# Start-up rework of the gated convolution pair: first-weight loads, staging of image 0, and the order of ScalarE's opening instructions

A Trainium2 kernel in raw Bass, reviewed for correctness before it was run.

## The reference

~~~python
import numpy as np
import jax
import jax.numpy as jnp
def _softmax(x, axis=-1):
    return jax.nn.softmax(x, axis=axis)
def _gelu(x):
    return jax.nn.gelu(x, approximate=True)
def _silu(x):
    return jax.nn.silu(x)
def _sigmoid(x):
    return jax.nn.sigmoid(x)
def _layernorm(x, axis=-1, eps=1e-05):
    m = jnp.mean(x, axis=axis, keepdims=True)
    v = jnp.var(x, axis=axis, keepdims=True)
    return (x - m) / jnp.sqrt(v + eps)
def _scatter_add(tgt, idx, src, axis=0):
    return tgt.at[idx].add(src)
def _segment_sum(src, seg, n):
    return jax.ops.segment_sum(src, seg, n)
kernel_name = 'mk_conv_seq_d1_conv_nchw256_r4_849ad8'
def setup_inputs(seed: int=0):
    np.random.seed(seed)
    _w = jnp.asarray
    def _rec_inputs():
        import jax
        import jax.numpy as jnp
        _gk = jax.random.key(seed)
        x = -0.0003957 + 1 * jax.random.normal(jax.random.fold_in(_gk, 1), (16, 64, 56, 56), jnp.float32)
        return x
    x = _rec_inputs()
    def _L0_conv_setup():
        import jax, jax.numpy as jnp
        import numpy as np
        EPS = 1e-05
        CG_GROUPS = 4
        CG_ALPHA = 2.0
        def conv3x3(x, w, stride=1):
            return jax.lax.conv_general_dilated(x, w, window_strides=(stride, stride), padding=((1, 1), (1, 1)), dimension_numbers=('NCHW', 'OIHW', 'NCHW'))
        def qconv_cg(x, w, theta):
            cin = x.shape[1]
            base = cin // CG_GROUPS
            yp = conv3x3(x[:, :base], w[:, :base])
            yr = conv3x3(x[:, base:], w[:, base:])
            d = jax.nn.sigmoid(CG_ALPHA * (yp - theta[None, :, None, None]))
            return yp + d * yr
        def bn(x, gamma, beta, mean, var):
            inv = gamma * jax.lax.rsqrt(var + EPS)
            return x * inv[None, :, None, None] + (beta - mean * inv)[None, :, None, None]
        key = jax.random.key(seed)
        k0, k1, k2 = jax.random.split(key, 3)
        C = 64
        x = jax.random.normal(k0, (16, C, 56, 56), jnp.float32)
        scale = 1.0 / np.sqrt(C * 9)
        w_a = jax.random.normal(k1, (C, C, 3, 3), jnp.float32) * scale
        w_b = jax.random.normal(k2, (C, C, 3, 3), jnp.float32) * scale
        z = jnp.zeros((C,), jnp.float32)
        o = jnp.ones((C,), jnp.float32)
        return dict(x=x, w_a=w_a, theta_a=z, gamma_a=o, beta_a=z, mean_a=z, var_a=o, w_b=w_b, theta_b=z, gamma_b=o, beta_b=z, mean_b=z, var_b=o)
    _L0_conv_all = _L0_conv_setup()
    _L0_conv_in = {k: v for k, v in _L0_conv_all.items() if k in ('w_a', 'theta_a', 'gamma_a', 'beta_a', 'mean_a', 'var_a', 'w_b', 'theta_b', 'gamma_b', 'beta_b', 'mean_b', 'var_b')}
    del _L0_conv_all
    return {'x': x, 'L0_conv_w_a': _L0_conv_in['w_a'], 'L0_conv_theta_a': _L0_conv_in['theta_a'], 'L0_conv_gamma_a': _L0_conv_in['gamma_a'], 'L0_conv_beta_a': _L0_conv_in['beta_a'], 'L0_conv_mean_a': _L0_conv_in['mean_a'], 'L0_conv_var_a': _L0_conv_in['var_a'], 'L0_conv_w_b': _L0_conv_in['w_b'], 'L0_conv_theta_b': _L0_conv_in['theta_b'], 'L0_conv_gamma_b': _L0_conv_in['gamma_b'], 'L0_conv_beta_b': _L0_conv_in['beta_b'], 'L0_conv_mean_b': _L0_conv_in['mean_b'], 'L0_conv_var_b': _L0_conv_in['var_b']}
def reference(x, L0_conv_w_a, L0_conv_theta_a, L0_conv_gamma_a, L0_conv_beta_a, L0_conv_mean_a, L0_conv_var_a, L0_conv_w_b, L0_conv_theta_b, L0_conv_gamma_b, L0_conv_beta_b, L0_conv_mean_b, L0_conv_var_b):
    import jax
    import jax.numpy as jnp
    def _L0_conv_ref(x, w_a, theta_a, gamma_a, beta_a, mean_a, var_a, w_b, theta_b, gamma_b, beta_b, mean_b, var_b):
        import jax, jax.numpy as jnp
        import numpy as np
        EPS = 1e-05
        CG_GROUPS = 4
        CG_ALPHA = 2.0
        def conv3x3(x, w, stride=1):
            return jax.lax.conv_general_dilated(x, w, window_strides=(stride, stride), padding=((1, 1), (1, 1)), dimension_numbers=('NCHW', 'OIHW', 'NCHW'))
        def qconv_cg(x, w, theta):
            cin = x.shape[1]
            base = cin // CG_GROUPS
            yp = conv3x3(x[:, :base], w[:, :base])
            yr = conv3x3(x[:, base:], w[:, base:])
            d = jax.nn.sigmoid(CG_ALPHA * (yp - theta[None, :, None, None]))
            return yp + d * yr
        def bn(x, gamma, beta, mean, var):
            inv = gamma * jax.lax.rsqrt(var + EPS)
            return x * inv[None, :, None, None] + (beta - mean * inv)[None, :, None, None]
        h = jax.nn.relu(bn(qconv_cg(x, w_a, theta_a), gamma_a, beta_a, mean_a, var_a))
        h = bn(qconv_cg(h, w_b, theta_b), gamma_b, beta_b, mean_b, var_b)
        return jax.nn.relu(x + h)
    def _gn(v, G=32, eps=1e-05):
        B_, C_, H_, W_ = v.shape
        g = v.reshape(B_, G, C_ // G, H_, W_)
        m = jnp.mean(g, axis=(2, 3, 4), keepdims=True)
        s = jnp.var(g, axis=(2, 3, 4), keepdims=True)
        return ((g - m) / jnp.sqrt(s + eps)).reshape(v.shape)
    def _ln_c(v, eps=1e-06):
        m = jnp.mean(v, axis=1, keepdims=True)
        s = jnp.var(v, axis=1, keepdims=True)
        return (v - m) / jnp.sqrt(s + eps)
    def _ln_t(v, eps=1e-05):
        m = jnp.mean(v, axis=-1, keepdims=True)
        s = jnp.var(v, axis=-1, keepdims=True)
        return (v - m) / jnp.sqrt(s + eps)
    def _to_tokens(v):
        B_, C_, H_, W_ = v.shape
        return v.reshape(B_, C_, H_ * W_).transpose(0, 2, 1)
    def _from_tokens(t, like):
        B_, C_, H_, W_ = like.shape
        return t.transpose(0, 2, 1).reshape(B_, C_, H_, W_)
    x = _L0_conv_ref(x, L0_conv_w_a, L0_conv_theta_a, L0_conv_gamma_a, L0_conv_beta_a, L0_conv_mean_a, L0_conv_var_a, L0_conv_w_b, L0_conv_theta_b, L0_conv_gamma_b, L0_conv_beta_b, L0_conv_mean_b, L0_conv_var_b)
    return x
_drawn_inputs = setup_inputs
def setup_inputs(seed=0):
    import zlib
    import numpy as np
    out = dict(_drawn_inputs(seed))
    spreads = {'L0_conv_theta_a': (0.0, 0.428),
     'L0_conv_gamma_a': (1.0, 0.2),
     'L0_conv_beta_a': (0.0, 0.1),
     'L0_conv_mean_a': (0.0, 0.1),
     'L0_conv_var_a': (1.0, 0.2),
     'L0_conv_theta_b': (0.0, 0.352),
     'L0_conv_gamma_b': (1.0, 0.2),
     'L0_conv_beta_b': (0.0, 0.1),
     'L0_conv_mean_b': (0.0, 0.1),
     'L0_conv_var_b': (1.0, 0.2)}
    factors = {}
    for name, (base, spread) in spreads.items():
        noise = np.random.default_rng([zlib.crc32(name.encode()), seed]).standard_normal(out[name].shape)
        drawn = base * np.exp(spread * noise) if base else spread * noise
        out[name] = jnp.asarray(drawn.astype(out[name].dtype))
    for name, factor in factors.items():
        out[name] = (out[name] * factor).astype(out[name].dtype)
    return out
~~~

## The kernel before

This version passed the check below.

~~~python
from contextlib import ExitStack
import concourse.bass as bass
from concourse import mybir
ALU = mybir.AluOpType
ACT = mybir.ActivationFunctionType
F32 = mybir.dt.float32
F32R = mybir.dt.float32r
P = 128
EPS = 1e-5
ALPHA = 2.0
GROUPS = 4
TAPS = 3
BANK = 512
GR = 16
ROWS = 2 * GR
BLK, BLK_B = 8, 9
SHORT, SHORT_PAIRS = 7, 2
YR_BANKS, YP_BANKS = 5, 3
TURNS = ((0, 1, 2, 3), (0, 3, 2, 1), (1, 0, 3, 2), (2, 1, 0, 3))
ROUND = len(TURNS)
OFFSET = (2, 0, 6, 12)
EARLY = 3
WARM, BRIDGE = 10, 4
WARM_BANK = 4
XH_IMGS, X_IMGS, H_IMGS, MIX, Z_RING, OUT_RING = 4, 5, 4, 4, 4, 4
MARGIN = 8
SOON = 4
def gated_conv_pair_kernel(nc, x, w_a, theta_a, gamma_a, beta_a, mean_a, var_a,
                           w_b, theta_b, gamma_b, beta_b, mean_b, var_b, out):
    B, C, H, W = x.shape
    assert C == GROUPS * GR and GROUPS * ROWS == P and B % 2 == 0
    SLOTS = H // 2
    XS = SLOTS + 1
    PITCH = W + 1
    HALF = BLK // 2
    HRING = H_IMGS * SLOTS
    EDGE = BLK
    assert BLK_B * PITCH - 1 <= BANK and SLOTS == 3 * BLK + HALF == 3 * BLK_B + 1 and B % EDGE == 0
    a_slots = []
    for pair in range(B // 2):
        size = SHORT if pair < SHORT_PAIRS else BLK
        for img in (2 * pair, 2 * pair + 1):
            a_slots += [[(img, t, size)] for t in range(0, SLOTS - size + 1, size)]
        if SLOTS % size:
            assert SLOTS % size == HALF
            a_slots.append([(2 * pair, SLOTS - HALF, HALF), (2 * pair + 1, SLOTS - HALF, HALF)])
    NA = len(a_slots)
    a_of = {(img, t): n for n, parts in enumerate(a_slots) for img, first, k in parts
            for t in range(first, first + k)}
    NB, NE = 3 * B, B // EDGE
    second = []
    for img in range(B):
        second += [("b", 3 * img + r) for r in range(3)]
        if img == EDGE:
            second.append(("e", 0))
    second[-4:] = [second[-3], second[-2], second[-4], second[-1], ("e", 1)]
    def b_slots(n):
        return n // 3, 1 + n % 3 * BLK_B, BLK_B
    def a_needed(blk):
        kind, n = blk
        if kind == "e":
            return a_of[(n + 1) * EDGE - 1, SLOTS - 1] + 1
        img, s0, k = b_slots(n)
        return max(a_of[img, t] for t in range(s0 - 1, s0 + k)) + 1
    order, place = [], {}
    for n in range(NA + len(second)):
        na = sum(kind == "a" for kind, m in order)
        nb = len(order) - na
        ready = nb < len(second) and na >= a_needed(second[nb]) and place["a", a_needed(second[nb]) - 1] + MARGIN <= n
        blk = second[nb] if na == NA or ready and order[-1][0] == "a" else ("a", na)
        place[blk] = n
        order.append(blk)
    TOTAL = len(order)
    assert TOTAL % ROUND == 0
    AHEAD = sum(kind == "a" for kind, n in order[:2 * ROUND])
    def turn(g, b):
        return TURNS[g].index(b % ROUND)
    def visited(g, visit):
        return visit // ROUND * ROUND + TURNS[g][visit % ROUND]
    def visits(g, b):
        return b // ROUND * ROUND + turn(g, b) + 1
    def bank_groups(b):
        return sorted(range(1, GROUPS), key=lambda g: turn(g, b) * 18 + OFFSET[g])
    def group_before(g, b):
        if g == 0 or g == bank_groups(b)[0]:
            return None
        return bank_groups(b)[bank_groups(b).index(g) - 1]
    def slots_of(blk):
        kind, n = blk
        return BLK_B if kind == "b" else EDGE if kind == "e" else sum(k for img, t, k in a_slots[n])
    def leading(blk):
        return 1 - slots_of(blk) % 2
    second_of = {blk: n for n, blk in enumerate(second)}
    def residual_done(img):
        return second_of["b", 3 * img + 2] + 1
    IN_BANK = (TOTAL - 3, TOTAL - 2)
    BY_TWO = len(second) - 2
    edge_sources = [n for n, parts in enumerate(a_slots) if parts[0][1] == 0 or parts[0][1] + parts[0][2] == SLOTS]
    chunks = []
    for parts in a_slots:
        img, t, k = parts[0]
        last = XS if t + k + HALF >= SLOTS else t + k + 1
        chunks.append((img, t + 1 if t else 0, last) if len(parts) == 1 else None)
    def chunks_needed(n):
        return sum(c is not None for c in chunks[:n + 1])
    with ExitStack() as ctx:
        def sb(name, shape, dt=F32):
            return ctx.enter_context(nc.sbuf_tensor(name, shape, dt))
        def sem(name):
            return ctx.enter_context(nc.semaphore(name))
        x32 = sb("x32", [P, X_IMGS * XS, W])
        x_hi = sb("x_hi", [P, XH_IMGS, 1 + XS * PITCH + 1], F32R)
        x_lo = sb("x_lo", [P, XH_IMGS, 1 + XS * PITCH + 1], F32R)
        h_hi = sb("h_hi", [P, 1 + HRING * PITCH + 1], F32R)
        h_lo = sb("h_lo", [P, 1 + HRING * PITCH + 1], F32R)
        mix = sb("mix", [P, MIX, BLK_B * W])
        z = sb("z", [P, Z_RING, BLK * W])
        rows_out = sb("rows_out", [P, OUT_RING, BLK_B * W])
        EDGE_COLS = 1 + EDGE * PITCH + 1
        x_edge = sb("x_edge", [P, EDGE * W])
        HALF_NAT = GR * TAPS * TAPS
        natural = sb("natural", [P, 5, HALF_NAT])
        w_t = sb("w_t", [P, 2 * TAPS, P])
        e_hi = sb("e_hi", [P, 2, EDGE_COLS], F32R)
        e_lo = sb("e_lo", [P, 2, EDGE_COLS], F32R)
        w_hi = [sb(f"w_hi{k}", [P, 2 * TAPS, P], F32R) for k in range(2)]
        w_lo = [sb(f"w_lo{k}", [P, 2 * TAPS, P], F32R) for k in range(2)]
        w_edge_hi = sb("w_edge_hi", [P, 2 * TAPS, P], F32R)
        w_edge_lo = sb("w_edge_lo", [P, 2 * TAPS, P], F32R)
        ident = sb("ident", [C, C])
        prm_rows = sb("prm_rows", [10, C])
        prm_dup = sb("prm_dup", [10, C, 2])
        prm = sb("prm", [P, 2, 5])
        veps = sb("veps", [P, 2])
        rvar = sb("rvar", [P, 2])
        rstd0 = sb("rstd0", [P, 2])
        sq = sb("sq", [P, 2])
        corr = sb("corr", [P, 2])
        rstd = sb("rstd", [P, 2])
        inv = sb("inv", [P, 2])
        mi = sb("mi", [P, 2])
        shift = sb("shift", [P, 2])
        gate_bias = sb("gate_bias", [P, 2])
        probe = sb("probe", [P, 2])
        psum_flat = ctx.enter_context(nc.psum_tensor("acc", [P, 8 * BANK], F32))
        psum = psum_flat[:].rearrange("p (b n) -> p b n", n=BANK)
        w_landed = [sem(f"w_landed{c}") for c in "ab"]
        prm_landed = sem("prm_landed")
        ident_ready = sem("ident_ready")
        wzeros_ready = sem("wzeros_ready")
        wt_ready = [sem(f"wt_ready{c}") for c in "ab"]
        w_landed_pool = sem("w_landed_pool")
        wtap_ready = sem("wtap_ready")
        whi_ready = sem("whi_ready")
        wlo_ready = sem("wlo_ready")
        prmdup_ready = sem("prmdup_ready")
        prmT_ready = sem("prmT_ready")
        rvar_ready = sem("rvar_ready")
        rstd0_ready = sem("rstd0_ready")
        prm_chain = sem("prm_chain")
        consts_ready = sem("consts_ready")
        xpads_zero = sem("xpads_zero")
        xcols_zero = sem("xcols_zero")
        probe_zero = sem("probe_zero")
        zlast_ready = sem("zlast_ready")
        hpads_zero = sem("hpads_zero")
        x_first = [sem(f"x_first{n}") for n in range(2)]
        x_second = sem("x_second")
        x_landed = [sem(f"x_landed{n}") for n in range(X_IMGS)]
        xhi0_ready = sem("xhi0_ready")
        xhi_ready = sem("xhi_ready")
        xlo_ready = sem("xlo_ready")
        visit_done = [sem(f"visit_done{g}") for g in range(GROUPS)]
        gate_ready = sem("gate_ready")
        gated_ready = sem("gated_ready")
        za_ready = sem("za_ready")
        zb_ready = sem("zb_ready")
        summed_ready = sem("summed_ready")
        hhi_ready = sem("hhi_ready")
        hlo_ready = sem("hlo_ready")
        out_ready = sem("out_ready")
        last_ready = sem("last_ready")
        out_stored = [sem(f"out_stored{n}") for n in range(OUT_RING)]
        wedge_zero = sem("wedge_zero")
        wedge_ready = sem("wedge_ready")
        ecols_zero = sem("ecols_zero")
        edges_ready = sem("edges_ready")
        x_edge_landed = [sem(f"x_edge_landed{n}") for n in range(NE)]
        def slots(tile, t, k):
            return tile[:, 1 + t * PITCH:1 + (t + k) * PITCH].rearrange("p (s w) -> p s w", w=PITCH)
        def rows_of(bank, blk):
            first, k = bank * BANK, slots_of(blk)
            if leading(blk):
                at = psum_flat[:, first:first + k * PITCH]
            elif bank:
                at = psum_flat[:, first - 1:first - 1 + k * PITCH]
            else:
                return psum_flat[:, 0:k * PITCH].rearrange("p (s w) -> p s w", w=PITCH)[:, :, :W]
            return at.rearrange("p (s w) -> p s w", w=PITCH)[:, :, 1:]
        def filter_rows(zeros_first, r, dx):
            three = zeros_first.rearrange("o (z i a b) -> o i z a b", z=3, a=TAPS, b=TAPS)
            if r == 0:
                return three[:, :, 0:2, 0, dx]
            if r == TAPS:
                return three[:, :, 1:3, TAPS - 1, dx]
            return three[:, :, 1, r - 1:r + 1, dx]
        def yr_rows(b):
            return rows_of(b % YR_BANKS, order[b])
        def yp_rows(b):
            return rows_of(YR_BANKS + b % YP_BANKS, order[b])
        def mixed(b):
            return mix[:, b % MIX, 0:slots_of(order[b]) * W]
        def mix_rows(b):
            return mixed(b).rearrange("p (s w) -> p s w", w=W)
        def z_of(n):
            return z[:, n % Z_RING, 0:slots_of(("a", n)) * W]
        z_last = z[:, NA % Z_RING, 0:EDGE * W]
        def out_of(m):
            return rows_out[:, m % OUT_RING, 0:slots_of(second[m]) * W]
        def in_middle(tile, n):
            parts = a_slots[n]
            img, s, k = parts[0]
            t = (img % H_IMGS) * SLOTS + s
            if len(parts) == 1:
                return slots(tile, t, k)[:, :, 1:1 + W]
            pair = slots(tile, (img % H_IMGS) * SLOTS, 2 * SLOTS).rearrange("p (i s) w -> p i s w", i=2)
            return pair[:, :, s:s + k, 1:1 + W]
        def as_block(tile, n):
            if len(a_slots[n]) == 1:
                return tile.rearrange("p (s w) -> p s w", w=W)
            return tile.rearrange("p (i s w) -> p i s w", i=2, w=W)
        def x_chunk(n):
            img, s0, s1 = chunks[n]
            t = (img % X_IMGS) * XS
            return x32[:, t + s0:t + s1, :]
        def split_chunk(tile, n):
            img, s0, s1 = chunks[n]
            return slots(tile[:, img % XH_IMGS], s0, s1 - s0)[:, :, 1:1 + W]
        def edges_kept(eng, n):
            img, t, k = a_slots[n][0]
            img += len(a_slots[n]) - 1
            if n in edge_sources and img >= H_IMGS:
                kept = a_of[img - H_IMGS, t if t == 0 else SLOTS - 1]
                eng.wait_ge(edges_ready, 2 * (edge_sources.index(kept) + 1))
        def load_w(eng, w, g, done):
            eng.dma_start(natural[g * ROWS:(g + 1) * ROWS, 1:4:2],
                          w.rearrange("(h o) (g i) a b -> g o h (i a b)", h=2, g=GROUPS)[g]).then_inc(done, 16)
        block = ctx.enter_context(nc.Block())
        x_rows = x.rearrange("b c (s q) w -> b q c s w", q=2)
        out_rows = out.rearrange("b c (s q) w -> b q c s w", q=2)
        def rows_at(tile, slot0, dram, img, q, s0, s1):
            if q == 0:
                lo, hi, back = max(s0, 1), s1, 1
            else:
                lo, hi, back = s0, min(s1, SLOTS), 0
            return tile[q:P:2, slot0 + lo:slot0 + hi, :], dram[img, 1 - q, :, lo - back:hi - back, :]
        def load_x(eng, img, s0, s1, done, parities=(0, 1)):
            for q in parities:
                to, src = rows_at(x32, (img % X_IMGS) * XS, x_rows, img, q, s0, s1)
                eng.dma_start(to, src).then_inc(done, 16)
        def store_half(eng, m, q):
            kind, n = second[m]
            if kind == "e":
                to = out[n * EDGE:(n + 1) * EDGE, :, 0 if q else H - 1].rearrange("b c w -> c b w")
            else:
                img, s0, k = b_slots(n)
                to = out_rows[img, 1 - q, :, s0 - 1 + q:s0 - 1 + q + k]
            eng.dma_start(to, rows_out[q:P:2, m % OUT_RING, 0:slots_of(second[m]) * W].rearrange(
                "p (s w) -> p s w", w=W)).then_inc(out_stored[m % OUT_RING], 16)
        @block.sync
        def _(sp):
            def store(m):
                if m == len(second) - 1:
                    sp.wait_ge(last_ready, 1)
                else:
                    sp.wait_ge(out_ready, m + 1)
                for q in range(1 if m >= BY_TWO else 2):
                    store_half(sp, m, q)
            def load_x_edge(n):
                for q, row in ((0, H - 1), (1, 0)):
                    sp.dma_start(x_edge[q:P:2].rearrange("p (b w) -> p b w", w=W),
                                 x[n * EDGE:(n + 1) * EDGE, :, row].rearrange("b c w -> c b w")
                                 ).then_inc(x_edge_landed[n], 16)
            load_w(sp, w_a, 0, w_landed[0])
            sp.wait_ge(xpads_zero, 1)
            load_x(sp, 0, 0, SHORT + 1, x_first[0], (0,))
            load_x(sp, 0, SHORT + 1, 2 * SHORT + 1, x_second, (0,))
            load_x(sp, 0, 2 * SHORT + 1, XS, x_landed[0])
            sp.wait_ge(xpads_zero, 2)
            load_x(sp, 1, 0, SHORT + 1, x_first[1])
            load_x(sp, 1, SHORT + 1, XS, x_landed[1])
            sp.wait_ge(wt_ready[0], 2)
            for g in range(GROUPS):
                load_w(sp, w_b, g, w_landed[1])
            load_x(sp, 2, 0, XS, x_landed[2])
            for img in range(3, X_IMGS):
                sp.wait_ge(visit_done[1], 2 * img)
                load_x(sp, img, 0, XS, x_landed[img])
            load_x_edge(0)
            for m, (kind, n) in enumerate(second):
                if kind == "b" and n % 3 == 0 and 0 < n and n // 3 - 1 + X_IMGS < B:
                    img = n // 3 - 1
                    sp.wait_ge(zb_ready, residual_done(img))
                    load_x(sp, img + X_IMGS, 0, XS, x_landed[img % X_IMGS])
                if kind == "b" and n == 3 * EDGE + 6:
                    sp.wait_ge(zb_ready, second_of["e", 0] + 1)
                    load_x_edge(1)
                store(m)
            for n in range(OUT_RING):
                sp.wait_ge(out_stored[n], 32 * len(range(n, len(second), OUT_RING)))
        @block.gpsimd
        def _(pool):
            for g in (2, 3):
                load_w(pool, w_a, g, w_landed_pool)
            nc.gpsimd.memset(ident[:], 0.0).then_inc(ident_ready, 1)
            pool.wait_ge(ident_ready, 1)
            nc.gpsimd.affine_select(out=ident[:], in_=ident[:], compare_op=ALU.not_equal, fill=1.0,
                                    base=0, pattern=[[-1, C]], channel_multiplier=1
                                    ).then_inc(ident_ready, 1)
            rows = [theta_a, gamma_a, beta_a, mean_a, var_a, theta_b, gamma_b, beta_b, mean_b, var_b]
            for n, v in enumerate(rows):
                pool.dma_start(prm_rows[n:n + 1, :], v.rearrange("(a c) -> a c", a=1)
                               ).then_inc(prm_landed, 16)
            for t in (h_hi, h_lo):
                nc.gpsimd.memset(t[:, 0:1].bitcast(F32), 0.0)
                nc.gpsimd.memset(t[:, 1::PITCH].bitcast(F32), 0.0).then_inc(hpads_zero, 2)
            for n, t in enumerate((w_edge_hi, w_edge_lo)):
                nc.gpsimd.memset(t[:].bitcast(F32), 0.0).then_inc(wedge_zero, 1)
                pool.wait_ge(wedge_zero, n + 1)
                pool.wait_ge((whi_ready, wlo_ready)[n], 4)
                for c in range(2):
                    nc.gpsimd.tensor_copy(t[:, c * TAPS:(c + 1) * TAPS, c:P:2],
                                          (w_hi[1], w_lo[1])[n][:, c * TAPS:(c + 1) * TAPS, c:P:2]
                                          ).then_inc(wedge_ready, 1)
            for t in (e_hi, e_lo):
                nc.gpsimd.memset(t[:].bitcast(F32), 0.0).then_inc(ecols_zero, 1)
            pool.wait_ge(ecols_zero, 2)
            for n in edge_sources:
                img, s, k = a_slots[n][0]
                if img == EDGE and s == 0:
                    for g in range(GROUPS):
                        pool.wait_ge(visit_done[g], visits(g, place["e", 0]))
                pair = len(a_slots[n])
                for tile, h, ready in ((e_hi, h_hi, hhi_ready), (e_lo, h_lo, hlo_ready)):
                    pool.wait_ge(ready, (n + 1) * (2 if tile is e_lo else 1))
                    at, to = (SLOTS - 1, tile[:, 0]) if s else (0, tile[:, 1])
                    src = slots(h, (img % H_IMGS) * SLOTS, pair * SLOTS).rearrange("p (i s) w -> p i s w", i=pair)
                    nc.gpsimd.tensor_copy(slots(to, img % EDGE, pair), src[:, :, at]).then_inc(edges_ready, 1)
            m = len(second) - 1
            pool.wait_ge(za_ready, NA + 1)
            pool.wait_ge(x_edge_landed[NE - 1], 32)
            pool.wait_ge(out_stored[m % OUT_RING], 32 * (m // OUT_RING))
            nc.gpsimd.tensor_tensor(out_of(m), z_last, x_edge[:, :], ALU.add).then_inc(zlast_ready, 1)
        @block.tensor
        def _(pe):
            def zeros(n):
                return nc.const_aps.tensor(0.0, (P, n), F32).bitcast(F32R)
            def zeros_product(n):
                return pe.matmul(psum[:, WARM_BANK, 0:n], zeros(P), zeros(n), start=True, stop=True)
            for n in range(WARM):
                zeros_product(BANK)
            for n in range(BRIDGE):
                zeros_product(P)
            def moving(blk, part, c, dx, g):
                kind, n = blk
                rows = slice(g * ROWS, (g + 1) * ROWS)
                back = 1 - leading(blk)
                if kind == "a":
                    tile = (x_hi, x_lo)[part]
                    parts = a_slots[n]
                    img, s, k = parts[0]
                    at = back + (s + c) * PITCH + dx
                    if len(parts) == 1:
                        return tile[rows, img % XH_IMGS, at:at + k * PITCH - back]
                    return tile[rows, img % XH_IMGS:img % XH_IMGS + 2, at:at + k * PITCH]
                if kind == "e":
                    return (e_hi, e_lo)[part][rows, c, dx:dx + EDGE * PITCH]
                img, s, k = b_slots(n)
                at = back + ((img % H_IMGS) * SLOTS + s - 1 + c) * PITCH + dx
                return (h_hi, h_lo)[part][rows, at:at + k * PITCH - back]
            def sums(bank, blk):
                kind, n = blk
                to = psum[:, bank, 0:slots_of(blk) * PITCH - 1 + leading(blk)]
                if kind == "a" and len(a_slots[n]) == 2:
                    return to.rearrange("p (i w) -> p i w", i=2)
                return to
            UNITS = 2 * TAPS * 3
            SPARE = SHORT * PITCH - 1
            def unit(g, b, u):
                kind, n = blk = order[b]
                hi, lo = {"a": (w_hi[0], w_lo[0]), "b": (w_hi[1], w_lo[1]), "e": (w_edge_hi, w_edge_lo)}[kind]
                kind3, tap = divmod(u, 2 * TAPS)
                part, w = ((0, hi), (0, lo), (1, hi))[kind3]
                c, dx = divmod(tap, TAPS)
                bank = YR_BANKS + b % YP_BANKS if g == 0 else b % YR_BANKS
                alone = g == 0
                return pe.matmul(sums(bank, blk), w[g * ROWS:(g + 1) * ROWS, tap],
                                 moving(blk, part, c, dx, g),
                                 start=(u == 0 and (alone or g == bank_groups(b)[0])),
                                 stop=(u == UNITS - 1 and (alone or g == bank_groups(b)[-1])))
            def begins(g, visit):
                return UNITS * visit + (0 if g == 0 and visit < EARLY else OFFSET[g])
            steps = {}
            for g in (1, 2, 3, 0):
                for visit in range(TOTAL):
                    for u in range(UNITS):
                        steps.setdefault(begins(g, visit) + u, []).append((g, visit, u))
            second_begun = []
            for step in sorted(steps):
                if step == 24:
                    pe.wait_ge(ident_ready, 2)
                    pe.wait_ge(prmdup_ready, 2)
                    pe.transpose(psum[:, 7, 0:10], prm_dup[:].rearrange("n c q -> n (c q)"),
                                 ident[0:10, 0:10]).then_inc(prmT_ready, 1)
                for g in (2, 3):
                    if step < OFFSET[g]:
                        if step == 0:
                            pe.wait_ge(xhi0_ready, 1)
                            pe.wait_ge(wtap_ready, 1)
                        pe.matmul(psum[:, g - 1, 0:SPARE], w_hi[0][g * ROWS:(g + 1) * ROWS, 0],
                                  x_hi[g * ROWS:(g + 1) * ROWS, 0, 1:1 + SPARE], start=True, stop=True)
                for g, visit, u in steps[step]:
                    b = visited(g, visit)
                    kind, n = blk = order[b]
                    if u == 0 and g == bank_groups(b)[0]:
                        if kind == "a":
                            if n == 0:
                                pe.wait_ge(xhi0_ready, 1)
                                pe.wait_ge(wtap_ready, 1)
                            else:
                                pe.wait_ge(xhi_ready, chunks_needed(n) - 1)
                        else:
                            pe.wait_ge(hhi_ready, a_needed((kind, n)))
                            if (kind, n) == ("b", 0):
                                pe.wait_ge(hpads_zero, 4)
                            if kind == "e":
                                pe.wait_ge(edges_ready, 2 * (edge_sources.index(a_needed(blk) - 1) + 1))
                                pe.wait_ge(wedge_ready, 4)
                        if b >= YR_BANKS:
                            pe.wait_ge(gated_ready, b - YR_BANKS + 1)
                    if b == 0 and g == 1 and u == 1:
                        pe.wait_ge(whi_ready, 1)
                    if b == 0 and g == 1 and u == TAPS:
                        pe.wait_ge(whi_ready, 2)
                    if b == 0 and g == 1 and u in (2 * TAPS, 3 * TAPS):
                        pe.wait_ge(wlo_ready, u // TAPS - 1)
                    if u == 4 * TAPS and g == bank_groups(b)[0]:
                        if kind == "a":
                            pe.wait_ge(xlo_ready, chunks_needed(n))
                        else:
                            pe.wait_ge(hlo_ready, 2 * a_needed((kind, n)))
                    if u == 0 and group_before(g, b):
                        pe.wait_ge(visit_done[group_before(g, b)], visits(group_before(g, b), b))
                    if g == 0 and u == 0 and b >= YP_BANKS:
                        pe.wait_ge(gate_ready, b - YP_BANKS + 1)
                        was, m = order[b - YP_BANKS]
                        if was == "a":
                            pe.wait_ge(za_ready, m + 1)
                        else:
                            pe.wait_ge(zb_ready, second_of[was, m] + 1)
                    if g == 0 and u == 0 and b == 2:
                        pe.wait_ge(rvar_ready, 1)
                    if kind == "b" and not second_begun:
                        second_begun.append(b)
                        pe.wait_ge(whi_ready, 4)
                        pe.wait_ge(wlo_ready, 4)
                    mm = unit(g, b, u)
                    if u == UNITS - 1:
                        mm.then_inc(visit_done[g], 1)
        @block.scalar
        def _(act):
            def weights_hi(k, taps):
                return nc.scalar.activation(w_hi[k][:, taps], w_t[:, taps], ACT.Copy)
            def second_weights_hi(c):
                act.wait_ge(wt_ready[1], 2)
                weights_hi(1, slice(c * TAPS, (c + 1) * TAPS)).then_inc(whi_ready, 1)
            def split_hi(n):
                if chunks[n] is None:
                    return
                img, s0, s1 = chunks[n]
                if img == 1 and s0 == 0:
                    act.wait_ge(x_first[1], 32)
                elif img == 0 and s0 == SHORT + 1:
                    act.wait_ge(x_second, 32)
                elif s0 == (2 * SHORT + 1, SHORT + 1, 0)[min(img, 2)]:
                    act.wait_ge(x_landed[img % X_IMGS], 32 * (img // X_IMGS + 1))
                nc.scalar.activation(split_chunk(x_hi, n), x_chunk(n), ACT.Copy).then_inc(xhi_ready, 1)
            load_w(nc.scalar, w_a, 1, w_landed[0])
            act.wait_ge(xpads_zero, 1)
            load_x(nc.scalar, 0, 0, SHORT + 1, x_first[0], (1,))
            load_x(nc.scalar, 0, SHORT + 1, 2 * SHORT + 1, x_second, (1,))
            act.wait_ge(xcols_zero, 1)
            act.wait_ge(x_first[0], 32)
            nc.scalar.activation(split_chunk(x_hi, 0), x_chunk(0), ACT.Copy).then_inc(xhi0_ready, 1)
            act.wait_ge(wt_ready[0], 1)
            weights_hi(0, slice(0, 1)).then_inc(wtap_ready, 1)
            weights_hi(0, slice(1, TAPS)).then_inc(whi_ready, 1)
            act.wait_ge(wt_ready[0], 2)
            weights_hi(0, slice(TAPS, 2 * TAPS)).then_inc(whi_ready, 1)
            for n in range(1, SOON):
                split_hi(n)
            act.wait_ge(probe_zero, 1)
            nc.scalar.activation(probe[:, 0:1], probe[:, 0:1], ACT.Sqrt)
            act.wait_ge(rvar_ready, 2)
            nc.scalar.activation(rstd0[:], rvar[:], ACT.Sqrt).then_inc(rstd0_ready, 1)
            nc.scalar.activation(probe[:, 1:2], probe[:, 1:2], ACT.Sigmoid)
            for n in range(SOON, AHEAD - 2):
                split_hi(n)
            act.wait_ge(consts_ready, 1)
            def gate(b):
                kind, n = order[b]
                k = 0 if kind == "a" else 1
                act.wait_ge(visit_done[0], visits(0, b))
                if b >= MIX:
                    was, m = order[b - MIX]
                    if was == "a":
                        act.wait_ge(hlo_ready, 2 * (m + 1))
                    else:
                        act.wait_ge(summed_ready, b - MIX + 1)
                nc.scalar.activation(mix_rows(b), yp_rows(b), ACT.Sigmoid, scale=ALPHA,
                                     bias=gate_bias[:, k:k + 1]).then_inc(gate_ready, 1)
                if kind == "a":
                    if n >= Z_RING:
                        act.wait_ge(summed_ready, place["a", n - Z_RING] + 1)
                    nc.scalar.activation(z_of(n).rearrange("p (s w) -> p s w", w=W), yp_rows(b), ACT.Identity,
                                         scale=inv[:, 0:1], bias=shift[:, 0:1]).then_inc(za_ready, 1)
                elif b == TOTAL - 1:
                    nc.scalar.activation(z_last.rearrange("p (s w) -> p s w", w=W), yp_rows(b), ACT.Identity,
                                         scale=inv[:, 1:2], bias=shift[:, 1:2]).then_inc(za_ready, 1)
            def finish(b):
                kind, n = order[b]
                act.wait_ge(summed_ready, b + 1)
                if kind == "a":
                    if n == 0:
                        act.wait_ge(hpads_zero, 4)
                    edges_kept(act, n)
                    nc.scalar.activation(in_middle(h_hi, n), as_block(mixed(b), n), ACT.Relu
                                         ).then_inc(hhi_ready, 1)
                    return
                m = second_of[kind, n]
                nc.scalar.activation(out_of(m), out_of(m), ACT.Relu, bias=shift[:, 1:2]).then_inc(out_ready, 1)
                if m >= BY_TWO:
                    act.wait_ge(out_ready, m + 1)
                    store_half(nc.scalar, m, 1)
            def split_ahead(first):
                for kind, n in order[first:first + ROUND]:
                    if kind == "a":
                        split_hi(n)
            for c in range(2):
                gate(c)
                split_hi(AHEAD - 2 + c)
            for first in range(0, TOTAL, ROUND):
                late = first + ROUND == TOTAL
                for b in range(first if first else 2, first + ROUND - late):
                    gate(b)
                if late:
                    finish(first)
                    gate(TOTAL - 1)
                if first == 0:
                    for c in range(2):
                        second_weights_hi(c)
                for b in range(first + late, first + ROUND - late):
                    finish(b)
                split_ahead(first + 2 * ROUND)
            act.wait_ge(last_ready, 1)
            store_half(nc.scalar, len(second) - 1, 1)
        @block.vector
        def _(dve):
            def zero_x_pads(lo, hi):
                pads = x32[:, lo * XS:hi * XS].rearrange("p (i s) w -> p i s w", s=XS)
                nc.vector.memset(pads[:, :, 0:XS:XS - 1, :], 0.0).then_inc(xpads_zero, 1)
            zero_x_pads(0, 1)
            nc.vector.memset(natural[:, 0:5:2], 0.0).then_inc(wzeros_ready, 1)
            zero_x_pads(1, X_IMGS)
            for t in (x_hi, x_lo):
                nc.vector.memset(t[:, :, 0].bitcast(F32), 0.0)
                last = nc.vector.memset(t[:, :, 1::PITCH].bitcast(F32), 0.0)
            last.then_inc(xcols_zero, 1)
            nc.vector.memset(probe[:], 0.0).then_inc(probe_zero, 1)
            def transposed(k, c):
                for mq in range(2):
                    for h in range(2):
                        rows = filter_rows(natural[:, 2 * h:2 * h + 3].rearrange("p z n -> p (z n)"),
                                           2 * c - mq + 1, slice(0, TAPS))
                        to = w_t[:, c * TAPS:(c + 1) * TAPS].rearrange("p t (o q) -> p t o q", q=2)
                        last = nc.vector.transpose(to[:, :, h * ROWS:(h + 1) * ROWS, mq],
                                                   rows.rearrange("p i q b -> p b i q"))
                last.then_inc(wt_ready[k], 1)
            def weights_lo(k, c):
                taps = slice(c * TAPS, (c + 1) * TAPS)
                nc.vector.tensor_tensor(w_lo[k][:, taps], w_t[:, taps], w_hi[k][:, taps].bitcast(F32),
                                        ALU.subtract).then_inc(wlo_ready, 1)
            def first_weights():
                dve.wait_ge(w_landed[0], 32)
                dve.wait_ge(w_landed_pool, 32)
                dve.wait_ge(wzeros_ready, 1)
                for c in range(2):
                    transposed(0, c)
                for c in range(2):
                    dve.wait_ge(whi_ready, c + 1)
                    weights_lo(0, c)
            def second_weights():
                dve.wait_ge(w_landed[1], 16 * GROUPS)
                for c in range(2):
                    transposed(1, c)
            def second_weights_lo(c):
                dve.wait_ge(whi_ready, 3 + c)
                weights_lo(1, c)
            chain = [0]
            def link(ins):
                chain[0] += 1
                ins.then_inc(prm_chain, 1)
                dve.wait_ge(prm_chain, chain[0])
            def batch_norms():
                dve.wait_ge(prmT_ready, 1)
                nc.vector.tensor_copy(prm[:].rearrange("p k n -> p (k n)"), psum[:, 7, 0:10]
                                      ).then_inc(rvar_ready, 1)
                dve.wait_ge(rvar_ready, 1)
                theta, gamma, beta, mean, var = (prm[:, :, n] for n in range(5))
                link(nc.vector.tensor_scalar(veps[:], var, EPS, None, ALU.add))
                nc.vector.reciprocal(rvar[:], veps[:]).then_inc(rvar_ready, 1)
                dve.wait_ge(rstd0_ready, 1)
                link(nc.vector.tensor_tensor(sq[:], rstd0[:], rstd0[:], ALU.mult))
                link(nc.vector.tensor_tensor(corr[:], sq[:], veps[:], ALU.mult))
                link(nc.vector.tensor_scalar(corr[:], corr[:], -0.5, 1.5, ALU.mult, ALU.add))
                link(nc.vector.tensor_tensor(rstd[:], rstd0[:], corr[:], ALU.mult))
                link(nc.vector.tensor_tensor(inv[:], gamma, rstd[:], ALU.mult))
                link(nc.vector.tensor_tensor(mi[:], mean, inv[:], ALU.mult))
                link(nc.vector.tensor_tensor(shift[:], beta, mi[:], ALU.subtract))
                nc.vector.tensor_scalar(gate_bias[:], theta, -ALPHA, None, ALU.mult
                                        ).then_inc(consts_ready, 1)
            def split_lo(n):
                if chunks[n] is None:
                    return
                if n:
                    dve.wait_ge(xhi_ready, chunks_needed(n) - 1)
                else:
                    dve.wait_ge(xhi0_ready, 1)
                nc.vector.tensor_tensor(split_chunk(x_lo, n), x_chunk(n), split_chunk(x_hi, n).bitcast(F32),
                                        ALU.subtract).then_inc(xlo_ready, 1)
            first_weights()
            for n in range(SOON):
                split_lo(n)
            dve.wait_ge(prm_landed, 160)
            for q in range(2):
                nc.vector.tensor_copy(prm_dup[:, :, q], prm_rows[:]).then_inc(prmdup_ready, 1)
            batch_norms()
            for n in range(SOON, AHEAD - 2):
                split_lo(n)
            for c in range(2):
                split_lo(AHEAD - 2 + c)
            second_weights()
            def gated(b):
                dve.wait_ge(gate_ready, b + 1)
                last = bank_groups(b)[-1]
                dve.wait_ge(visit_done[last], visits(last, b))
                nc.vector.tensor_tensor(mix_rows(b), mix_rows(b), yr_rows(b), ALU.mult).then_inc(gated_ready, 1)
            def row_free(m):
                if m >= OUT_RING:
                    dve.wait_ge(out_stored[m % OUT_RING], 32 * (m // OUT_RING))
            def out_rows_of(m):
                return out_of(m).rearrange("p (s w) -> p s w", w=W)
            def with_input(b):
                kind, n = order[b]
                if kind == "a" or b == TOTAL - 1:
                    return
                m = second_of[kind, n]
                dve.wait_ge(gate_ready, b + 1)
                if b not in IN_BANK:
                    row_free(m)
                if kind == "e":
                    dve.wait_ge(x_edge_landed[n], 32)
                    was = x_edge.rearrange("p (s w) -> p s w", w=W)
                else:
                    img, s, k = b_slots(n)
                    t = (img % X_IMGS) * XS + s
                    was = x32[:, t:t + k, :]
                to = yp_rows(b) if b in IN_BANK else out_rows_of(m)
                nc.vector.scalar_tensor_tensor(to, yp_rows(b), inv[:, 1:2], was, ALU.mult, ALU.add
                                               ).then_inc(zb_ready, 1)
            def summed(b):
                kind, n = order[b]
                dve.wait_ge(gated_ready, b + 1)
                if kind == "a":
                    dve.wait_ge(za_ready, n + 1)
                    nc.vector.scalar_tensor_tensor(mixed(b), mixed(b), inv[:, 0:1], z_of(n), ALU.mult, ALU.add
                                                   ).then_inc(summed_ready, 1)
                else:
                    m = second_of[kind, n]
                    if b == TOTAL - 1:
                        dve.wait_ge(zlast_ready, 1)
                    else:
                        dve.wait_ge(zb_ready, m + 1)
                    if b in IN_BANK:
                        row_free(m)
                        nc.vector.scalar_tensor_tensor(out_rows_of(m), mix_rows(b), inv[:, 1:2], yp_rows(b),
                                                       ALU.mult, ALU.add).then_inc(summed_ready, 1)
                        return
                    nc.vector.scalar_tensor_tensor(out_of(m), mixed(b), inv[:, 1:2], out_of(m), ALU.mult, ALU.add
                                                   ).then_inc(summed_ready, 1)
            def low_parts(b):
                kind, n = order[b]
                if kind != "a":
                    return
                dve.wait_ge(hhi_ready, n + 1)
                edges_kept(dve, n)
                images = len(a_slots[n])
                for i in range(images):
                    part = [in_middle(h_lo, n), as_block(mixed(b), n), in_middle(h_hi, n).bitcast(F32)]
                    if images == 2:
                        part = [t[:, i] for t in part]
                    nc.vector.scalar_tensor_tensor(part[0], part[1], 0.0, part[2], ALU.max, ALU.subtract
                                                   ).then_inc(hlo_ready, 2 // images)
            def split_ahead(first):
                for kind, n in order[first:first + ROUND]:
                    if kind == "a":
                        split_lo(n)
            for first in range(0, TOTAL, ROUND):
                for b in range(first, first + 3):
                    with_input(b)
                for b in range(first, first + 3):
                    gated(b)
                    summed(b)
                with_input(first + 3)
                gated(first + 3)
                summed(first + 3)
                for b in range(first, first + ROUND):
                    low_parts(b)
                split_ahead(first + 2 * ROUND)
                if first == 0:
                    for c in range(2):
                        second_weights_lo(c)
            m = len(second) - 1
            dve.wait_ge(summed_ready, TOTAL)
            nc.vector.tensor_scalar(out_of(m), out_of(m), 0.0, None, ALU.max).then_inc(last_ready, 1)
_PARAMS = [f"L0_conv_{n}_{c}" for c in "ab" for n in ("w", "theta", "gamma", "beta", "mean", "var")]
_INS = ["x"] + _PARAMS
def kernel(**inputs):
    import numpy as _np
    import concourse.bacc as _bacc
    from concourse import mybir as _mybir
    from concourse.bass_utils import run_bass_kernel_spmd as _run
    nc = _bacc.Bacc("TRN2", target_bir_lowering=False, num_devices=1)
    arrays, args = {}, []
    for name in _INS:
        a = _np.ascontiguousarray(inputs[name])
        arrays[f"in_{name}_dram"] = a
        args.append(nc.dram_tensor(f"in_{name}_dram", a.shape, _mybir.dt.from_np(a.dtype), kind="ExternalInput").ap())
    shape = inputs["x"].shape
    args.append(nc.dram_tensor("out_0_dram", shape, _mybir.dt.from_np(_np.dtype("float32")), kind="ExternalOutput").ap())
    gated_conv_pair_kernel(nc, *args)
    r = _run(nc, [arrays], core_ids=[0])
    return r.results[0]["out_0_dram"]
~~~

## The change

The change shortens the time before the first real matmul. All four groups of `w_a` now load through the SP and ACT queues on one semaphore, so the Pool queue no longer takes part. Image 0 arrives in four pieces, with a new `x_third` piece split between SP and ACT so that the third block can be split sooner. ScalarE runs a small Copy on `probe` early, so that its first table load happens while it would otherwise wait, and it rounds the first filter tap before the first input chunk; one bridging matmul is dropped.

~~~diff
--- before.py
+++ after.py
@@ -19,9 +19,9 @@
 TURNS = ((0, 1, 2, 3), (0, 3, 2, 1), (1, 0, 3, 2), (2, 1, 0, 3))
 ROUND = len(TURNS)
 OFFSET = (2, 0, 6, 12)
 EARLY = 3
-WARM, BRIDGE = 10, 4
+WARM, BRIDGE = 10, 3
 WARM_BANK = 4
 XH_IMGS, X_IMGS, H_IMGS, MIX, Z_RING, OUT_RING = 4, 5, 4, 4, 4, 4
 MARGIN = 8
 SOON = 4
@@ -148,9 +148,8 @@
         prm_landed = sem("prm_landed")
         ident_ready = sem("ident_ready")
         wzeros_ready = sem("wzeros_ready")
         wt_ready = [sem(f"wt_ready{c}") for c in "ab"]
-        w_landed_pool = sem("w_landed_pool")
         wtap_ready = sem("wtap_ready")
         whi_ready = sem("whi_ready")
         wlo_ready = sem("wlo_ready")
         prmdup_ready = sem("prmdup_ready")
@@ -165,8 +164,9 @@
         zlast_ready = sem("zlast_ready")
         hpads_zero = sem("hpads_zero")
         x_first = [sem(f"x_first{n}") for n in range(2)]
         x_second = sem("x_second")
+        x_third = sem("x_third")
         x_landed = [sem(f"x_landed{n}") for n in range(X_IMGS)]
         xhi0_ready = sem("xhi0_ready")
         xhi_ready = sem("xhi_ready")
         xlo_ready = sem("xlo_ready")
@@ -280,13 +280,15 @@
                 for q, row in ((0, H - 1), (1, 0)):
                     sp.dma_start(x_edge[q:P:2].rearrange("p (b w) -> p b w", w=W),
                                  x[n * EDGE:(n + 1) * EDGE, :, row].rearrange("b c w -> c b w")
                                  ).then_inc(x_edge_landed[n], 16)
-            load_w(sp, w_a, 0, w_landed[0])
+            for g in (0, 1):
+                load_w(sp, w_a, g, w_landed[0])
             sp.wait_ge(xpads_zero, 1)
             load_x(sp, 0, 0, SHORT + 1, x_first[0], (0,))
             load_x(sp, 0, SHORT + 1, 2 * SHORT + 1, x_second, (0,))
-            load_x(sp, 0, 2 * SHORT + 1, XS, x_landed[0])
+            load_x(sp, 0, 2 * SHORT + 1, 3 * SHORT + 1, x_third, (0,))
+            load_x(sp, 0, 3 * SHORT + 1, XS, x_landed[0])
             sp.wait_ge(xpads_zero, 2)
             load_x(sp, 1, 0, SHORT + 1, x_first[1])
             load_x(sp, 1, SHORT + 1, XS, x_landed[1])
             sp.wait_ge(wt_ready[0], 2)
@@ -309,10 +311,8 @@
             for n in range(OUT_RING):
                 sp.wait_ge(out_stored[n], 32 * len(range(n, len(second), OUT_RING)))
         @block.gpsimd
         def _(pool):
-            for g in (2, 3):
-                load_w(pool, w_a, g, w_landed_pool)
             nc.gpsimd.memset(ident[:], 0.0).then_inc(ident_ready, 1)
             pool.wait_ge(ident_ready, 1)
             nc.gpsimd.affine_select(out=ident[:], in_=ident[:], compare_op=ALU.not_equal, fill=1.0,
                                     base=0, pattern=[[-1, C]], channel_multiplier=1
@@ -481,26 +481,31 @@
                 if img == 1 and s0 == 0:
                     act.wait_ge(x_first[1], 32)
                 elif img == 0 and s0 == SHORT + 1:
                     act.wait_ge(x_second, 32)
-                elif s0 == (2 * SHORT + 1, SHORT + 1, 0)[min(img, 2)]:
+                elif img == 0 and s0 == 2 * SHORT + 1:
+                    act.wait_ge(x_third, 32)
+                elif s0 == (3 * SHORT + 1, SHORT + 1, 0)[min(img, 2)]:
                     act.wait_ge(x_landed[img % X_IMGS], 32 * (img // X_IMGS + 1))
                 nc.scalar.activation(split_chunk(x_hi, n), x_chunk(n), ACT.Copy).then_inc(xhi_ready, 1)
-            load_w(nc.scalar, w_a, 1, w_landed[0])
+            for g in (2, 3):
+                load_w(nc.scalar, w_a, g, w_landed[0])
             act.wait_ge(xpads_zero, 1)
             load_x(nc.scalar, 0, 0, SHORT + 1, x_first[0], (1,))
             load_x(nc.scalar, 0, SHORT + 1, 2 * SHORT + 1, x_second, (1,))
+            load_x(nc.scalar, 0, 2 * SHORT + 1, 3 * SHORT + 1, x_third, (1,))
+            act.wait_ge(probe_zero, 1)
+            nc.scalar.activation(probe[:, 0:1], probe[:, 0:1], ACT.Copy)
+            act.wait_ge(wt_ready[0], 1)
+            weights_hi(0, slice(0, 1)).then_inc(wtap_ready, 1)
             act.wait_ge(xcols_zero, 1)
             act.wait_ge(x_first[0], 32)
             nc.scalar.activation(split_chunk(x_hi, 0), x_chunk(0), ACT.Copy).then_inc(xhi0_ready, 1)
-            act.wait_ge(wt_ready[0], 1)
-            weights_hi(0, slice(0, 1)).then_inc(wtap_ready, 1)
             weights_hi(0, slice(1, TAPS)).then_inc(whi_ready, 1)
             act.wait_ge(wt_ready[0], 2)
             weights_hi(0, slice(TAPS, 2 * TAPS)).then_inc(whi_ready, 1)
             for n in range(1, SOON):
                 split_hi(n)
-            act.wait_ge(probe_zero, 1)
             nc.scalar.activation(probe[:, 0:1], probe[:, 0:1], ACT.Sqrt)
             act.wait_ge(rvar_ready, 2)
             nc.scalar.activation(rstd0[:], rvar[:], ACT.Sqrt).then_inc(rstd0_ready, 1)
             nc.scalar.activation(probe[:, 1:2], probe[:, 1:2], ACT.Sigmoid)
@@ -590,10 +595,9 @@
                 taps = slice(c * TAPS, (c + 1) * TAPS)
                 nc.vector.tensor_tensor(w_lo[k][:, taps], w_t[:, taps], w_hi[k][:, taps].bitcast(F32),
                                         ALU.subtract).then_inc(wlo_ready, 1)
             def first_weights():
-                dve.wait_ge(w_landed[0], 32)
-                dve.wait_ge(w_landed_pool, 32)
+                dve.wait_ge(w_landed[0], 16 * GROUPS)
                 dve.wait_ge(wzeros_ready, 1)
                 for c in range(2):
                     transposed(0, c)
                 for c in range(2):
~~~

## The check

The check is the build for the chip, then a run in the instruction-level simulator with its race detector on. The run must end, and the outputs must be finite and agree with the reference within bounds. The ways it can end:

A. it passes
B. a data race: two accesses to the same memory (SBUF, PSUM or DRAM) that nothing orders, a PSUM bank conflict among them
C. a semaphore race: a wait that different increments can meet, or an increment or clear that is not ordered with a wait and can change what the wait sees
D. deadlock or hang: instructions wait on each other for ever, whether the build finds the cycle, the simulator stops, or the run times out
E. NaN or inf turns up in an output or on the way
F. wrong values: finite, but they differ from the reference by more than the check allows
G. a read of memory that was never written or still holds another tile's data, or an access out of bounds
H. the build refuses the kernel: no space, an operand or instruction that the hardware rules do not allow, or a check of the builder such as low-precision accumulation
I. the chip stops the program with an error

## The review, before the run

**Weights.** `w_landed[0]` now receives four DMAs, two from SP and two from ACT, 64 in all. DVE waits `16 * GROUPS` = 64, the full count. The DMAs fill `natural` columns 1 and 3, and the memset fills columns 0, 2 and 4, so they are disjoint. The `w_b` reload still waits `wt_ready[0]` at 2, which follows DVE's reads. No use of `w_landed_pool` remains.

**Image 0.** SHORT = 7, SLOTS = 28, XS = 29.
- The chunks of image 0 are 0..8, 8..15, 15..22 and 22..29.
- The loads cover 0..8 (`x_first[0]`), 8..15 (`x_second`), 15..22 (`x_third`) and 22..29 (`x_landed[0]`).
- `split_hi` tests `s0` = 8, 15 and 22, one for each semaphore. Each semaphore gets two increments of 16 against a wait of 32.
- Image 5 reuses `x_landed[0]` and waits for 64, which is still right.
- Image 1 keeps `s0` = 0 and 8; later images keep 0.
- Both issuing queues wait `xpads_zero` before writing over the pad slots.
- DVE reads `x32` behind `xhi0_ready` for chunk 0 and `xhi_ready` for the others, so it inherits the DMA waits.

**Deadlock.** ACT now waits `probe_zero`, then `wt_ready[0]` ≥ 1, then `x_first[0]`. DVE issues the pad memsets, the probe memset and both `transposed(0, c)` calls before it waits on `whi_ready`. The weight DMAs are issued before any wait. There is no cycle.

**PE.** It waits for both `xhi0_ready` and `wtap_ready` before using either operand, so swapping their production is harmless. Taps 1 and 2 remain behind `whi_ready` ≥ 1. BRIDGE = 3 only removes a zero product into bank 4. Bank use, start flags and numerics are unchanged.

**`probe`, the least trusted place.** It is `[P, 2]`. Before the change, Sqrt used column 0 and Sigmoid used column 1, each once and in place, so no ScalarE instruction read another's result there. Now there are two writers of column 0:
- `nc.scalar.activation(probe[:, 0:1], probe[:, 0:1], ACT.Copy)`, with no `then_inc`;
- later `nc.scalar.activation(probe[:, 0:1], probe[:, 0:1], ACT.Sqrt)`, which reads and overwrites the same bytes.

That is a read after write and a write after write on one engine. The `probe_zero` wait orders only DVE's memset before the Copy.

An indirect chain could still order the pair, so every ACT wait between them matters: `wt_ready[0]` 1, `xcols_zero`, `x_first[0]`, `wt_ready[0]` 2, `x_second`, `x_third` and `x_landed[0]`.
- `wt_ready[0]` comes from DVE transposes issued before DVE's first wait on `whi_ready`.
- The ACT-issued x DMAs precede the Copy, and the SP ones depend only on `xpads_zero`.

None of these increments follows an ACT instruction at or after the Copy, so no semaphore carries the Copy's completion back to ACT. `rvar_ready` ≥ 2 would, but it is waited for after the Sqrt.

Program order seems not to be enough. The Trainium skill's "VectorE: DVE Perf Modes" reports stale same-engine reads without a semaphore, including a ScalarE accumulator output used by the next operation. The kernel pays for such waits elsewhere: `link`, `gated_ready` before `summed`, and `wedge_zero` before the Pool copies. The value is never used and seven activations lie between the pair, so real data would be safe. A detector that works from happens-before would still report the pair.

The remaining doubt is whether the detector exempts in-order ScalarE pairs. PE's repeated writes to `WARM_BANK` pass without semaphores, but no earlier ScalarE pair in this kernel shows the same exemption.

Chances: A 25%, B 69%, C 1%, D 1%, E 0.5%, F 1%, G 1%, H 1%, I 0.5%.

Forecast: B.

## The result

The version failed with a data race.

~~~text
RaceCondition: Single-core race (core 0)
READ(probe) without proper synchronization with prior op WRITE(probe) which is Activation instruction #6, but this READ is only synchronized with Activation instructions through #0.
Prior Instruction I-8997 : ACT Activation wait:S[probe_zero]>=1 out=[dt.float32@probe_set:[[2, 128], [1, 1]]] in=[dt.float32@probe_set:[[2, 128], [1, 1]], 0, 1, 0] func=ActivationFunctionType.Copy 
Current Instruction I-9012 : ACT Activation out=[dt.float32@probe_set:[[2, 128], [1, 1]]] in=[dt.float32@probe_set:[[2, 128], [1, 1]], 0, 1, 0] func=ActivationFunctionType.Sqrt 
~~~

## The repair

A later version passed the same check. Against the failing version:

~~~diff
--- before.py
+++ after.py
@@ -141,7 +141,7 @@
         mi = sb("mi", [P, 2])
         shift = sb("shift", [P, 2])
         gate_bias = sb("gate_bias", [P, 2])
-        probe = sb("probe", [P, 2])
+        probe = sb("probe", [P, 3])
         psum_flat = ctx.enter_context(nc.psum_tensor("acc", [P, 8 * BANK], F32))
         psum = psum_flat[:].rearrange("p (b n) -> p b n", n=BANK)
         w_landed = [sem(f"w_landed{c}") for c in "ab"]
@@ -494,7 +494,7 @@
             load_x(nc.scalar, 0, SHORT + 1, 2 * SHORT + 1, x_second, (1,))
             load_x(nc.scalar, 0, 2 * SHORT + 1, 3 * SHORT + 1, x_third, (1,))
             act.wait_ge(probe_zero, 1)
-            nc.scalar.activation(probe[:, 0:1], probe[:, 0:1], ACT.Copy)
+            nc.scalar.activation(probe[:, 2:3], probe[:, 2:3], ACT.Copy)
             act.wait_ge(wt_ready[0], 1)
             weights_hi(0, slice(0, 1)).then_inc(wtap_ready, 1)
             act.wait_ge(xcols_zero, 1)
~~~

## Which parts matter

Each of these was run through the same check:

- only the part of the repair at lines 144 to 144 (from `probe = sb("probe", [P, 2])`) of the failing version: failed with a data race, as before
- only the part of the repair at lines 497 to 497 (from `nc.scalar.activation(probe[:, 0:1], probe[:, 0:1], ACT.Copy)`) of the failing version: was refused by the build ("IndexError: slice (Some(2), Some(3), None) for dimension 1 is out of range [0, 2] for [128, 2] /   line 755, in kernel: gated_conv_pair_kernel(nc, *args) /   line 470, in gated_conv_pair_kernel: @block.scalar")

## Why

**The fault.** The change adds an early instruction in ScalarE's stream:

`nc.scalar.activation(probe[:, 0:1], probe[:, 0:1], ACT.Copy)`

It writes column 0 of `probe` and carries no `then_inc`. Later in the same stream stands the line that was already there:

`nc.scalar.activation(probe[:, 0:1], probe[:, 0:1], ACT.Sqrt)`

That line reads and overwrites the same bytes. Before the change, Sqrt was the only ScalarE instruction on column 0 and Sigmoid the only one on column 1. Each depended only on DVE's memset, which `probe_zero` orders.

**How the message comes about.** In code order the Copy comes first. Seven activations follow: tap 0, x chunk 0, taps 1 to 2, taps 3 to 5, and x chunks 1, 2 and 3. Then comes the Sqrt.

The detector does not take program order on ScalarE as completion. It wants a semaphore whose value implies that the Copy has finished. The waits ACT passes between the two are `wt_ready[0]` at 1 and 2, `xcols_zero`, `x_first[0]`, `x_second`, `x_third` and `x_landed[0]`.
- The first two semaphores come from DVE work that precedes DVE's first wait on an ACT result.
- The others come from DMAs that ACT issued before the Copy, or that SP issued after `xpads_zero`.

None of them follows the Copy, so ACT knows of no finished Activation instruction: "only synchronized with Activation instructions through #0". ACT issues two weight DMAs and three x DMAs before the Copy. If those five are counted, the Copy is the sixth, which fits "#6"; the tool does not state its counting rule.

The first wait that would bring the news back, `act.wait_ge(rvar_ready, 2)`, stands after the Sqrt. The tool reports the read. The write after write on the same bytes is also unordered, but it is not what was printed.

**The repair.** The line at 497 moves the Copy to `probe[:, 2:3]`. After that, no two ScalarE instructions touch the same column, so there is nothing left to order. This is a cure by separate memory, not a silenced check.

The line at 144 widens the tile to `[P, 3]` to make room. The existing `nc.vector.memset(probe[:], 0.0)` covers the new column too, so the Copy still reads written bytes behind `probe_zero`.

The part runs agree. Line 144 alone failed with a data race as before, since the Copy still used column 0. Line 497 alone was refused with an IndexError, since column 2 did not exist. Both lines are needed: one removes the race, the other makes it buildable.

**What has nothing to do with it.** The rest of the change stayed in the passing version: the `w_a` loads on one semaphore, `x_third`, BRIDGE = 3, the reordered tap and chunk, and the moved `probe_zero` wait.

**Not settled.** Ordering the pair with a `then_inc` on the Copy and a wait before the Sqrt was not run. The kernel uses that form where ACT waits on its own `out_ready` before `store_half`. No run shows whether the write after write alone would have been reported.

## On a chip

Harm to the output is not to be expected: no instruction outside these table-warming activations reads `probe`, so a stale read there changes no result, which rests on the code. The hazard class is real, since the Trainium skill's "VectorE: DVE Perf Modes" reports stale same-engine reads on trn2, one of them through a ScalarE accumulator output, but nothing shown measures a ScalarE pair with seven activations between.

## The review in hindsight

The review was right, and named the pair of instructions that the tool printed. The deciding step was to notice that the new Copy gave column 0 of `probe` a second ScalarE access, and then to test every ACT wait between the two for one that follows the Copy: "no semaphore carries the Copy's completion back to ACT". Seeing that `rvar_ready` at 2 is waited for only after the Sqrt closed the last escape.

It kept a real doubt, whether the detector exempts in-order ScalarE pairs; the run answers that it does not for this read.

One small flaw: "seven activations lie between the pair, so real data would be safe" leans on distance. The skill page measures that an intervening operation removes the stale read on the Vector engine, and gives no such figure for ScalarE. The other half of that sentence, that the value is never used, is the support that holds.

## What to carry to other kernels

When a change adds an instruction on a scratch or warm-up tile, list every other access to the same bytes, those on the same engine included. In this hand-synchronised kernel, program order on ScalarE did not satisfy the race detector, even with seven activations between and a value nobody uses. Look for a wait between the two whose increment cannot fire before the first instruction has completed, which coming later in the instruction stream does not by itself show, or, for two on one engine, an explicit drain between them; if there is neither, add one or give the new instruction bytes of its own (PE's repeated writes to `WARM_BANK` here pass without either). If the tile must grow for that, check that its initialisation covers the new part.
